# A change to a kernel

A Trainium2 kernel in raw Bass. Each change is traced through the code before it is run; then its result is given, and at the end why.

## The inputs

From the reference program:

~~~python
kernel_name = 'mk_gnn_preln_d2_gnn_r64_96c50f'
~~~

The reference program's inputs, by name, type and shape:

~~~text
x: float32 [50000, 128]
src: int32 [12500]
dst: int32 [12500]
edge_attr_128: float32 [12500, 128]
edge_weight1: float32 [12500, 1]
L0_gnn_W_in: float32 [128, 128]
L0_gnn_b_in: float32 [128]
L0_gnn_Wq: float32 [2, 128, 128]
L0_gnn_bq: float32 [2, 128]
L0_gnn_Wk: float32 [2, 128, 128]
L0_gnn_bk: float32 [2, 128]
L0_gnn_Wv: float32 [2, 128, 128]
L0_gnn_bv: float32 [2, 128]
L0_gnn_We: float32 [2, 1, 128]
L0_gnn_Wskip: float32 [2, 128, 128]
L0_gnn_bskip: float32 [2, 128]
L0_gnn_Wbeta: float32 [2, 384, 1]
L0_gnn_bn_gamma: float32 [2, 128]
L0_gnn_bn_beta: float32 [2, 128]
L1_gnn_u: float32 [64, 128]
L1_gnn_W1a: float32 [256, 256]
L1_gnn_b1a: float32 [256]
L1_gnn_W1b: float32 [256, 128]
L1_gnn_b1b: float32 [128]
L1_gnn_W2a: float32 [384, 256]
L1_gnn_b2a: float32 [256]
L1_gnn_W2b: float32 [256, 128]
L1_gnn_b2b: float32 [128]
~~~

## The kernel

This version passes the check below. Parts that the changes do not touch are left out, as marked.

~~~python
from collections import namedtuple
from contextlib import ExitStack, contextmanager
import concourse.bass as bass
from concourse import mybir
ALU = mybir.AluOpType
ACT = mybir.ActivationFunctionType
F32 = mybir.dt.float32
I32 = mybir.dt.int32
NODES, EDGES, D, HEADS, LAYERS = 50000, 12500, 128, 4, 2
HD = D // HEADS
TILE, TILES = 125, 4
CH = TILE * TILES
NCHUNK, ECHUNK = NODES // CH, EDGES // CH
# ... lines 14 to 16 left out
MAPW = 16
# ... lines 18 to 21 left out
def made(k):
    return k + AHEAD + 1
def pipeline(eng, n, unroll, stages, peel=0):
    head = max(lag for lag, _ in stages) + peel
    turns = (n - head) // unroll
    def peeled(t):
        for lag, stage in stages:
            if 0 <= t - lag < n:
                stage(t - lag, (t - lag) % unroll, (t - lag) // unroll)
    for t in range(head):
        peeled(t)
    with eng.Fori(0, turns) as i:
        for s in range(unroll):
            for lag, stage in stages:
                d = head + s - lag
                stage(unroll * i + d, d % unroll, i + d // unroll)
    for t in range(head + unroll * turns, n + head - peel):
        peeled(t)
@contextmanager
def phase(nc, name):
    sems, begin = [], []
    def sem(n, at=0):
        sems.append(nc.alloc_semaphore(f"{name}_{n}"))
# ... lines 45 to 62 left out
def hold(sp, seen, sem, value):
    sp.wait_ge(sem, value)
    sp.sem_inc(seen, 1)
def rows_of(table, row0):
    return table[bass.ds(row0, CH), :].rearrange("(p j) f -> p (j f)", j=TILES)
def cols_of(table, col0):
    return table[:, bass.ds(col0, CH)]
def move_rows(eng, out, in_, sem, n=16):
    eng.dma_start(out[0:SPLIT], in_[0:SPLIT]).then_inc(sem, n)
    eng.dma_start(out[SPLIT:TILE], in_[SPLIT:TILE]).then_inc(sem, n)
def flat(buf, q):
    return buf[:, q].rearrange("p j f -> p (j f)")
# ... lines 75 to 80 left out
def prepare(nc, a, w, scratch):
    with phase(nc, "prep") as ph, nc.Block() as block:
        loaded, ones_made, pool_made = ph.count("loaded"), ph.count("ones_made"), ph.count("pool_made")
# ... lines 84 to 100 left out
        ps = ph.ps("small")
# ... lines 102 to 229 left out
def to_rows(pe, ps, t, ident, ordered, sem):
    for j in range(TILES):
        last = pe.transpose(ps[0:TILE, j * D:(j + 1) * D], tile_cols(t, j, ordered), ident[:])
    last.then_inc(sem, 1)
def dense_first(nc, a, w, scratch):
    U = 4
    with phase(nc, "first") as ph:
        x = ph.sb("x", [TILE, U, TILES, D])
        xn = ph.sb("xn", [TILE, 2, TILES, D])
# ... lines 239 to 241 left out
        rstd = ph.sb("rstd", [TILE, 2, TILES])
        nb = ph.sb("nb", [TILE, 2, TILES])
        h0 = ph.sb("h0", [128, 2, CH])
        h1 = ph.sb("h1", [128, U, CH])
        sig = ph.sb("sig", [128, 2, CH])
# ... lines 247 to 249 left out
        psX = [ph.ps(f"psX{s}") for s in range(2)]
        psZ = [ph.ps(f"psZ{s}") for s in range(2)]
        x_loaded = ph.loaded("x_loaded", U)
        h1_stored, y_stored = ph.stored("h1_stored", U), ph.stored("y_stored", U)
        names = "stats seen aggr eps rstd nb xn xT h0 w_in h1 xz sig y ystats".split()
        m = Group(**{n: ph.stage(n + "_made") for n in names})
        with nc.Block() as block:
            @block.sync
            def _(sp):
# ... lines 259 to 262 left out
                def store_h(k, q, r):
                    hold(sp, ph.seen, m.h1, made(k))
                    sp.dma_start(cols_of(scratch.hT, k * CH), h1[:, q]).then_inc(h1_stored[q], 16)
                def store_y(k, q, r):
# ... lines 267 to 273 left out
            def _(dve):
                def stats(k, q, r):
# ... lines 276 to 278 left out
                def aggr(k, q, r):
# ... lines 280 to 282 left out
                def bias(k, q, r):
# ... lines 284 to 286 left out
                def make_h1(k, q, r):
# ... lines 288 to 291 left out
                def make_y(k, q, r):
# ... lines 293 to 297 left out
                def ystats(k, q, r):
# ... lines 299 to 302 left out
            def _(pool):
                def make_rstd(k, q, r):
# ... lines 305 to 311 left out
            def _(pe):
                def turn(k, q, r):
# ... lines 314 to 320 left out
                def skip(k, q, r):
# ... lines 322 to 327 left out
            def _(act):
                def make_xn(k, q, r):
# ... lines 330 to 336 left out
                def make_sig(k, q, r):
                    act.wait_ge(m.xz, made(k))
                    act.wait_ge(m.y, made(k - 2))
                    act.activation(sig[:, q % 2], psZ[q % 2][:, 0:CH], ACT.Sigmoid, bias=w.gate_b[:, 0:1]).then_inc(m.sig, 1)
                pipeline(act, NCHUNK, U, [(0, make_xn), (1, make_h0), (4, make_sig)])
def batch_norm_params(nc, w, l):
    with phase(nc, f"bn{l}") as ph, nc.Block() as block:
# ... lines 344 to 350 left out
        def _(dve):
# ... lines 352 to 371 left out
            after(dve.tensor_tensor(tmp[:, 6:7], tmp[:, 1:2], w.bn[:, 0:1], ALU.mult))
            after(dve.tensor_tensor(w.bn[:, 1:2], w.beta[:, l:l + 1], tmp[:, 6:7], ALU.subtract))
# ... lines 374 to 377 left out
def dense_second(nc, a, w, scratch):
    U = 4
    with phase(nc, "second") as ph:
        yin = ph.sb("yin", [128, U, CH])
        hin = ph.sb("hin", [128, U, CH])
        act1 = ph.sb("act1", [128, 2, CH])
        h2 = ph.sb("h2", [128, U, CH])
        rows = ph.sb("rows", [TILE, U, TILES, D])
        sig = ph.sb("sig", [128, 2, CH])
        y = ph.sb("y", [128, U, CH])
        psR = [ph.ps(f"psR{s}") for s in range(2)]
# ... lines 389 to 396 stand in the diff
            def _(sp):
                ph.start(sp)
                def load(k, q, r):
                    hold(sp, ph.seen, m.bn, made(k - U))
# ... lines 401 to 409 stand in the diff
                    sp.dma_start(dst[0:SPLIT], flat(rows, q)[0:SPLIT]).then_inc(rows_stored[q], 16)
                    sp.dma_start(dst[SPLIT:TILE], flat(rows, q)[SPLIT:TILE]).then_inc(rows_stored2[q], 16)
# ... lines 412 to 419 stand in the diff
            def _(act):
                def bn(k, q, r):
                    act.wait_ge(y_loaded[q], 16 * r + 16)
                    act.wait_ge(m.h2, made(k - 2))
                    act.activation(act1[:, q % 2], yin[:, q], ACT.Relu, bias=w.bn[:, 1:2], scale=w.bn[:, 0:1]).then_inc(m.bn, 1)
                def make_rows(k, q, r):
                    act.wait_ge(m.turned, made(k))
                    act.wait_ge(rows_stored[q], 16 * r + 16)
                    act.wait_ge(rows_stored2[q], 16 * r + 16)
                    act.copy(flat(rows, q), psR[q % 2][0:TILE]).then_inc(m.rows, 1)
                def make_sig(k, q, r):
# ... lines 431 to 443 stand in the diff
                    dve.wait_ge(m.sig, made(k))
                    dve.wait_ge(m.ystats, made(k - U))
                    dve.wait_ge(y_stored[q], 16 * r + 16)
                    dve.scalar_tensor_tensor(out=y[:, q], in0=psX[q % 2][:, 0:CH], scalar=w.bskip[:, 1:2],
                                             in1=sig[:, q % 2], op0=ALU.add, op1=ALU.mult).then_inc(m.y, 1)
# ... lines 449 to 455 stand in the diff
                    pe.wait_ge(m.h2, made(k))
                    pe.wait_ge(m.rows, made(k - 2))
                    to_rows(pe, psR[q % 2], h2[:, q], w.ident, False, m.turned)
                def skip(k, q, r):
# ... lines 460 to 474 stand in the diff
        st = ph.sb("st", [TILE, 4, TILES, 6])
        mv = ph.sb("mv", [TILE, 4, TILES, 2])
        ve = ph.sb("ve", [TILE, 4, TILES])
        rstd = ph.sb("rstd", [TILE, 4, TILES])
        nb = ph.sb("nb", [TILE, 4, TILES])
        g = ph.sb("g", [128, 2, CH])
        hid = ph.sb("hid", [128, 2, 2, CH])
        o = ph.sb("o", [TILE, 4, TILES, D])
# ... lines 483 to 492 stand in the diff
            def _(sp):
                ph.start(sp)
                def load(k, q, r):
# ... lines 496 to 506 stand in the diff
                    dst = rows_of(scratch.x1, k * CH)
                    sp.dma_start(dst[0:SPLIT], flat(x1, q)[0:SPLIT]).then_inc(x1_stored[q], 16)
                    sp.dma_start(dst[SPLIT:TILE], flat(x1, q)[SPLIT:TILE]).then_inc(x1_stored2[q], 16)
                def store_o(k, q, r):
                    q4 = q % 4
                    hold(sp, ph.seen, m.o, made(k))
# ... lines 513 to 519 stand in the diff
                for q in range(4):
                    for sems in (o_stored, o_stored2):
                        sp.wait_ge(sems[q], 16 + 16 * len(range(q, NCHUNK, 4)))
            @block.scalar
            def _(act):
# ... lines 525 to 531 stand in the diff
                    act.wait_ge(m.xT, made(k - 2))
                    norm_relu(act, xn[:, q % 2], x1[:, q], rstd[:, q % 4], nb[:, q % 4], m.xn)
                def make_g(k, q, r):
                    act.wait_ge(m.xT, made(k))
                    act.wait_ge(m.hidden, made(k - 2))
                    act.activation(g[:, q % 2], psT[q % 2][:, 0:CH], ACT.Identity).then_inc(m.g, 1)
                def make_hid0(k, q, r):
# ... lines 539 to 547 stand in the diff
                    pool.tensor_tensor(ve[:, q % 4], mv[:, q % 4, :, 1], w.eps[0:TILE, 0:TILES], ALU.add).then_inc(m.eps, 1)
                    pool.wait_ge(m.eps, made(k))
                    pool.tensor_tensor(rstd[:, q % 4], ve[:, q % 4], w.power[0:TILE, 0:TILES], ALU.pow).then_inc(m.rstd, 1)
                def add_bias(k, q, r):
# ... lines 552 to 574 stand in the diff
                    norm_stats(dve, x1[:, q], st[:, q % 4], m.stats)
                def aggr(k, q, r):
                    dve.wait_ge(m.stats, made(k))
                    dve.wait_ge(m.xn, made(k - 4))
                    norm_aggr(dve, st[:, q % 4], mv[:, q % 4], m.seen, m.aggr)
                def bias(k, q, r):
                    dve.wait_ge(m.rstd, made(k))
                    dve.wait_ge(m.xn, made(k - 4))
                    norm_bias(dve, nb[:, q % 4], mv[:, q % 4], rstd[:, q % 4], m.nb)
                def make_hid1(k, q, r):
                    dve.wait_ge(m.hidden, made(k))
                    dve.wait_ge(m.o_ps, made(k - 2))
                    dve.tensor_scalar(hid[:, q % 2, 1], psH[1][:, 0:CH], w.b2u[:, 1:2], 0.0, ALU.add, ALU.max).then_inc(m.hid1, 1)
                def make_o(k, q, r):
                    q4, r4 = q % 4, 2 * r + q // 4
                    dve.wait_ge(m.o_ps, made(k))
                    dve.wait_ge(m.x1b, made(k))
# ... lines 592 to 604 stand in the diff
                    to_T(pe, psT[q % 2], xn[:, q % 2], w.ident, m.xT)
                def hidden(k, q, r):
                    pe.wait_ge(m.g, made(k))
                    pe.wait_ge(m.hid0, made(k - 1))
                    pe.wait_ge(m.hid1, made(k - 1))
                    for h in range(2):
                        last = pe.matmul(psH[h][:, 0:CH], w.W2a[:, 0, h * 128:(h + 1) * 128], g[:, q % 2], start=True, stop=True)
                    last.then_inc(m.hidden, 1)
                def output(k, q, r):
                    pe.wait_ge(m.hid0, made(k))
                    pe.wait_ge(m.hid1, made(k))
                    pe.wait_ge(m.o, made(k - 2))
                    for j in range(TILES):
                        for h in range(2):
# ... lines 619 to 625 stand in the diff
    return scratch.dst_pad[0:1, bass.ds(col0, CH + 2)].to_broadcast([128, CH + 2])
def index_slot(table, e0):
    return table[bass.ds(e0, CH)].rearrange("(p j) -> p j", j=TILES)
def gather(pool, seen, rows, table, index, sem):
    pool.sem_inc(seen, 1)
    for j in range(TILES):
        pool.indirect_dma_start(rows[:, j], None, table, bass.IndirectOffsetOnAxis(index[:, j:j + 1], 0),
                                bounds_check=table.shape[0] - 1, oob_is_err=False).then_inc(sem, 16)
def scatter_ends(pool, seen, table, rows, index, sem):
    pool.sem_inc(seen, 1)
    for j in range(TILES):
        pool.indirect_dma_start(table, bass.IndirectOffsetOnAxis(index[:, j:j + 1], 0), rows[:, j], None,
                                bounds_check=table.shape[0] - 1, oob_is_err=False).then_inc(sem, 16)
def edge_first(nc, a, w, scratch):
    U = 4
    N2 = 2 * TILES
    with phase(nc, "efirst") as ph:
# ... lines 643 to 645 left out
        xn = ph.sb("xn", [TILE, 2, N2, D])
# ... lines 647 to 649 left out
        rstd = ph.sb("rstd", [TILE, U, N2])
        nb = ph.sb("nb", [TILE, U, N2])
# ... lines 652 to 654 left out
        cont = ph.sb("cont", [128, 2, CH])
# ... lines 656 to 659 left out
        sig = ph.sb("sig", [128, CH])
        yw = ph.sb("yw", [128, U, CH])
        ywn = ph.sb("ywn", [128, CH])
        psT = [ph.ps(f"psT{s}") for s in range(2)]
        psW = [ph.ps(f"psW{s}") for s in range(2)]
        psX, psZ = ph.ps("psX"), ph.ps("psZ")
        idx_loaded, win_loaded = ph.loaded("idx_loaded", U), ph.loaded("win_loaded", U)
        moved = ph.loaded("moved", U)
        xd_stored, hd_stored, hs_stored, yw_stored = (ph.stored(n, U) for n in ("xd_stored", "hd_stored", "hs_stored", "yw_stored"))
        names = "stats aggr_seen aggr eps rstd nb xn xT h0 w_in h1d h1s xz sig yw cont begun cnt rcnt ywn ywstats init"
        m = Group(**{n: ph.stage(n + "_made") for n in names.split()})
        per = 16 * 3 * TILES
        with nc.Block() as block:
            @block.sync
            def _(sp):
                ph.start(sp)
                def load(k, q, r):
                    hold(sp, ph.seen, m.stats, made(k - U))
                    sp.dma_start(di[:, q], index_slot(a["dst"], k * CH)).then_inc(idx_loaded[q], 16)
                    sp.dma_start(si[:, q], index_slot(a["src"], k * CH)).then_inc(idx_loaded[q], 16)
# ... lines 680 to 685 stand in the diff
                    hold(sp, ph.seen, moved[q], per * r + per)
                    move_rows(sp, rows_of(scratch.xd, k * CH), x[:, q, 0:TILES].rearrange("p j f -> p (j f)"), xd_stored[q])
                def store_h(k, q, r):
                    hold(sp, ph.seen, m.h1d, made(k))
                    sp.dma_start(cols_of(scratch.hdT, k * CH), h1[:, q, 0]).then_inc(hd_stored[q], 16)
                    hold(sp, ph.seen, m.h1s, made(k))
                    sp.dma_start(cols_of(scratch.hsT, k * CH), h1[:, q, 1]).then_inc(hs_stored[q], 16)
                def store_y(k, q, r):
                    hold(sp, ph.seen, m.yw, made(k))
                    sp.dma_start(cols_of(scratch.ywT, k * CH), yw[:, q]).then_inc(yw_stored[q], 16)
# ... lines 696 to 702 stand in the diff
                    sp.wait_ge(xd_stored[q], 16 + 32 * n)
                    for sems in (hd_stored, hs_stored, yw_stored, rcnt_stored):
                        sp.wait_ge(sems[q], 16 + 16 * n)
            @block.gpsimd
            def _(pool):
                def fetch(k, q, r):
                    pool.wait_ge(idx_loaded[q], 64 * r + 64)
                    pool.wait_ge(m.xn, made(k - U))
                    pool.wait_ge(xd_stored[q], 32 * r + 16)
                    gather(pool, ph.seen, x[:, q, 0:TILES], a["x"], di[:, q], moved[q])
                    gather(pool, ph.seen, x[:, q, TILES:N2], a["x"], si[:, q], moved[q])
                    scatter_ends(pool, ph.seen, scratch.node_map, er[:, q], ei[:, q], moved[q])
                def make_rstd(k, q, r):
                    pool.wait_ge(m.aggr, made(k))
                    pool.wait_ge(m.xn, made(k - U))
# ... lines 718 to 724 stand in the diff
                dve.memset(cnt[:, U - 1, CH - 1:CH], 0.0).then_inc(m.init, 1)
                dve.wait_ge(m.init, made(0))
                def stats(k, q, r):
                    dve.wait_ge(moved[q], per * r + per)
                    dve.wait_ge(m.aggr, made(k - U))
                    norm_stats(dve, x[:, q], st[:, q], m.stats)
                def aggr(k, q, r):
                    dve.wait_ge(m.stats, made(k))
                    dve.wait_ge(m.xn, made(k - U))
                    norm_aggr(dve, st[:, q], mv[:, q], m.aggr_seen, m.aggr)
                def bias(k, q, r):
                    dve.wait_ge(m.rstd, made(k))
                    dve.wait_ge(m.xn, made(k - U))
                    norm_bias(dve, nb[:, q], mv[:, q], rstd[:, q], m.nb)
                def make_h1(k, q, r):
                    dve.wait_ge(m.w_in, made(k))
                    dve.wait_ge(m.xz, made(k - U))
# ... lines 742 to 745 left out
                def make_cont(k, q, r):
                    dve.wait_ge(win_loaded[q], 16 * r + 16)
                    dve.wait_ge(m.ywn, made(k - 2))
                    dve.tensor_tensor(cont[:, q % 2], win[:, q, 2:CH + 2], win[:, q, 1:CH + 1], ALU.is_equal).then_inc(m.cont, 1)
                def count(k, q, r):
# ... lines 751 to 753 left out
                    dve.tensor_tensor_scan(cnt[:, q], begun[:], ones[:], cnt[:, (q - 1) % U, CH - 1:CH], ALU.mult, ALU.add).then_inc(m.cnt, 1)
# ... lines 755 to 757 left out
                def make_yw(k, q, r):
                    dve.wait_ge(m.sig, made(k))
                    dve.wait_ge(yw_stored[q], 16 * r + 16)
                    dve.scalar_tensor_tensor(out=yw[:, q], in0=psX[:, 0:CH], scalar=w.bskip[:, 0:1],
                                             in1=sig[:], op0=ALU.add, op1=ALU.mult).then_inc(m.yw, 1)
                    dve.wait_ge(m.yw, made(k))
                    dve.wait_ge(m.cont, made(k))
                    dve.wait_ge(m.ywstats, made(k - 1))
# ... lines 766 to 772 stand in the diff
                    pe.wait_ge(m.xn, made(k))
                    pe.wait_ge(m.h0, made(k - 1))
                    for j in range(N2):
                        last = pe.transpose(psT[j // TILES][:, (j % TILES) * TILE:(j % TILES + 1) * TILE], xn[:, q % 2, j], w.ident[0:TILE, 0:TILE])
                    last.then_inc(m.xT, 1)
                def first(k, q, r):
                    pe.wait_ge(m.h0, made(k))
# ... lines 780 to 783 left out
                def skip(k, q, r):
                    pe.wait_ge(m.h1d, made(k))
                    pe.wait_ge(m.yw, made(k - 1))
                    pe.matmul(psZ[:, 0:CH], w.gate_h[:, 0], h1[:, q, 0], start=True, stop=True)
                    pe.matmul(psX[:, 0:CH], w.Wskip[:, 0], h1[:, q, 0], start=True, stop=True).then_inc(m.xz, 1)
                pipeline(pe, ECHUNK, U, [(0, turn), (0, first), (0, skip)])
            @block.scalar
            def _(act):
                def make_xn(k, q, r):
                    act.wait_ge(m.nb, made(k))
# ... lines 794 to 800 left out
                def make_sig(k, q, r):
                    act.wait_ge(m.xz, made(k))
                    act.wait_ge(m.yw, made(k - 1))
                    act.activation(sig[:], psZ[:, 0:CH], ACT.Sigmoid, bias=w.gate_b[:, 0:1]).then_inc(m.sig, 1)
                pipeline(act, ECHUNK, U, [(0, make_xn), (0, make_h0), (0, make_sig)])
def map_sources(nc, a, scratch):
    U = 4
    with phase(nc, "map") as ph:
        si = ph.sb("si", [TILE, U, TILES], I32)
        rows = ph.sb("rows", [TILE, U, TILES, MAPW], I32)
        sr = ph.sb("sr", [TILE, U, TILES], I32)
        idx_loaded = ph.loaded("idx_loaded", U)
        moved, stored = ph.loaded("moved", U), ph.stored("stored", U)
        taken = ph.stage("taken")
        per = 16 * TILES
        with nc.Block() as block:
            @block.sync
            def _(sp):
# ... lines 819 to 822 left out
                def store(k, q, r):
# ... lines 824 to 829 left out
            def _(pool):
                def fetch(k, q, r):
# ... lines 832 to 842 left out
def attention(nc, a, w, scratch, l):
    U = 4
    with phase(nc, f"att{l}") as ph:
        hd, hs = ph.sb("hd", [128, U, CH]), ph.sb("hs", [128, U, CH])
# ... lines 847 to 849 left out
        cont, apart = ph.sb("cont", [128, U, CH + 1]), ph.sb("apart", [128, 2, CH])
# ... lines 851 to 855 left out
        yn = ph.sb("yn", [128, U, CH])
        psQ, psK, psA, psX, psZ = (ph.ps(n) for n in ("psQ", "psK", "psA", "psX", "psZ"))
# ... lines 858 to 862 left out
        with nc.Block() as block:
            @block.sync
            def _(sp):
# ... lines 866 to 873 left out
                def store(k, q, r):
# ... lines 875 to 880 left out
            def _(pe):
# ... lines 882 to 895 left out
                def skip(k, q, r):
# ... lines 897 to 949 left out
            def _(dve):
# ... lines 951 to 976 left out
                def sums(k, q, r):
# ... lines 978 to 986 left out
                    dve.tensor_tensor_scan(den[:, s], keep[:, s], ee[:, s, 1], den[:, p, CH - 1:CH], ALU.mult, ALU.add).then_inc(m.den, 1)
# ... lines 988 to 990 left out
                    dve.tensor_tensor_scan(num[:, s], keep[:, s], pv[:, s], num[:, p, CH - 1:CH], ALU.mult, ALU.add).then_inc(m.num, 1)
                def combine(k, q, r):
                    s = q % 2
                    dve.wait_ge(m.xz, made(k))
                    dve.wait_ge(m.o, made(k))
                    dve.scalar_tensor_tensor(out=dx[:, s], in0=psX[:, 0:CH], scalar=w.bskip[:, l:l + 1], in1=o[:, s],
# ... lines 997 to 999 left out
                    dve.scalar_tensor_tensor(out=gx[:, s], in0=th[:, s], scalar=1.0, in1=dx[:, s], op0=ALU.add, op1=ALU.mult).then_inc(m.gx, 1)
                    dve.wait_ge(m.gx, made(k))
                    dve.scalar_tensor_tensor(out=y[:, s], in0=gx[:, s], scalar=0.5, in1=o[:, s], op0=ALU.mult, op1=ALU.add).then_inc(m.y, 1)
                    dve.wait_ge(m.y, made(k))
                    dve.wait_ge(yn_stored[q], 16 * r + 16)
                    dve.wait_ge(m.ystats, made(k - U))
                    dve.scalar_tensor_tensor(out=yn[:, q], in0=cont[:, q, 1:CH + 1], scalar=-1.0, in1=y[:, s], op0=ALU.add, op1=ALU.mult).then_inc(m.yn, 1)
                    dve.wait_ge(m.yn, made(k))
# ... lines 1008 to 1031 stand in the diff
            def _(sp):
                ph.start(sp)
                def load(k, q, r):
                    hold(sp, ph.seen, last_of_slot, made(k - U))
                    hold(sp, ph.seen, m.hn, made(k - U))
                    sp.dma_start(yn[:, q], cols_of(scratch.ydT, col(k))).then_inc(in_loaded[q], 16)
                    sp.dma_start(hd[:, q], cols_of(scratch.hdT, col(k))).then_inc(in_loaded[q], 16)
                    sp.dma_start(win[:, q], edge_window(scratch, col(k))).then_inc(in_loaded[q], 16)
                    if l == 0:
                        sp.dma_start(yw[:, q], cols_of(scratch.ywT, col(k))).then_inc(in_loaded[q], 16)
                    else:
                        sp.dma_start(flat(xd, q), rows_of(scratch.xd, col(k))).then_inc(in_loaded[q], 16)
                def store(k, q, r):
                    hold(sp, ph.seen, m.hn, made(k))
# ... lines 1046 to 1117 stand in the diff
        si = ph.sb("si", [TILE, U, TILES], I32)
        rows = ph.sb("rows", [TILE, U, TILES, D])
        hs = ph.sb("hs", [128, U, CH])
        psT = [ph.ps(f"psT{s}") for s in range(2)]
        idx_loaded = ph.loaded("idx_loaded", U)
        moved, stored = ph.loaded("moved", U), ph.stored("stored", U)
        m = Group(xT=ph.stage("xT_made"), hs=ph.stage("hs_made"))
        per = 16 * TILES
        with nc.Block() as block:
            @block.sync
            def _(sp):
                ph.start(sp)
                def load(k, q, r):
                    hold(sp, ph.seen, m.xT, made(k - U))
                    sp.dma_start(si[:, q], index_slot(scratch.src_row, k * CH)).then_inc(idx_loaded[q], 16)
                def store(k, q, r):
                    hold(sp, ph.seen, m.hs, made(k))
                    sp.dma_start(cols_of(scratch.hsT, k * CH), hs[:, q]).then_inc(stored[q], 16)
# ... lines 1136 to 1139 left out
            def _(pool):
                def fetch(k, q, r):
# ... lines 1142 to 1146 left out
            def _(pe):
                def turn(k, q, r):
# ... lines 1149 to 1153 left out
            def _(act):
                def copy(k, q, r):
                    act.wait_ge(m.xT, made(k))
                    act.wait_ge(stored[q], 16 * r + 16)
                    act.activation(by_edge(hs[:, q]), by_tile(psT[q % 2]), ACT.Identity).then_inc(m.hs, 1)
                pipeline(act, ECHUNK, U, [(0, copy)])
def edge_last(nc, a, w, scratch, out):
    U = 4
    N2 = 2 * TILES
    with phase(nc, "elast") as ph:
# ... lines 1164 to 1167 left out
        xn = ph.sb("xn", [TILE, 2, N2, D])
# ... lines 1169 to 1171 left out
        rstd, nb = ph.sb("rstd", [TILE, 2, N2]), ph.sb("nb", [TILE, 2, N2])
# ... lines 1173 to 1175 left out
        cont = ph.sb("cont", [128, U, CH])
# ... lines 1177 to 1185 left out
        idx_loaded, in_loaded, x_loaded = (ph.loaded(n, U) for n in ("idx_loaded", "in_loaded", "x_loaded"))
# ... lines 1187 to 1191 left out
        with nc.Block() as block:
# ... lines 1193 to 1209 left out
            def _(pool):
                def fetch(k, q, r):
# ... lines 1212 to 1214 left out
                def make_rstd(k, q, r):
# ... lines 1216 to 1221 left out
                def add_bias(k, q, r):
# ... lines 1223 to 1237 left out
            def _(dve):
                dve.memset(tot[:, 1, CH - 1:CH], 0.0).then_inc(m.init, 1)
                dve.wait_ge(m.init, made(0))
                def stats(k, q, r):
# ... lines 1242 to 1245 left out
                def count(k, q, r):
# ... lines 1247 to 1251 left out
                def bias(k, q, r):
# ... lines 1253 to 1271 left out
                def output(k, q, r):
# ... lines 1273 to 1279 left out
            def _(pe):
                def turn(k, q, r):
# ... lines 1282 to 1293 left out
                def output(k, q, r):
# ... lines 1295 to 1308 left out
                def hidden(k, q, r):
# ... lines 1310 to 1326 left out
            def _(act):
                def make_xn(k, q, r):
# ... lines 1329 to 1331 left out
                def make_g(k, q, r):
# ... lines 1333 to 1353 left out
def program(nc, a, out):
    dram = lambda n, s, d=F32: nc.dram_tensor(n, s, d, kind="Internal").ap()
    scratch = Group(
# ... lines 1357 to 1359 left out
        hT=dram("hT", (128, NODES)), yT=dram("yT", (128, NODES)),
        h2=dram("h2_rows", (NODES + EDGES, D)), x1=dram("x1_rows", (NODES + EDGES, D)),
        xd=dram("xd_rows", (EDGES, D)), x1d=dram("x1d_rows", (EDGES, D)),
        hdT=dram("hdT", (128, EDGES)), hsT=dram("hsT", (128, EDGES)), ydT=dram("ydT", (128, EDGES)),
        ywT=dram("ywT", (128, EDGES)), rcntT=dram("rcntT", (128, EDGES)))
    with ExitStack() as ctx:
        sb = lambda n, s, d=F32: ctx.enter_context(nc.sbuf_tensor(n, s, d))
        L = LAYERS
        w = Group(
            W_in=sb("W_in", [128, D]), Wq=sb("Wq", [128, L, D]), Wk=sb("Wk", [128, L, D]), Wv=sb("Wv", [128, L, D]),
            Wskip=sb("Wskip", [128, L, D]), We=sb("We", [1, L, D]), gate_h=sb("gate_h", [128, L, D]),
# ... lines 1371 to 1374 left out
            gate_b=sb("gate_b", [128, L]), gate_bh=sb("gate_bh", [128, L]), b1a=sb("b1a", [128, 2]),
            b1b=sb("b1b", [128, 1]), b2u=sb("b2u", [128, 2]), b2b=sb("b2b", [TILE, D]),
            power=sb("power", [128, 2 * TILES]), eps=sb("eps", [128, 2 * TILES]), two=sb("two", [128, 1]),
            ystats=sb("ystats", [128, 6 * NCHUNK]), ends=sb("ends", [128, 6 * ECHUNK]), wends=sb("wends", [128, 6 * ECHUNK]),
            bn=sb("bn", [128, 2]))
# ... lines 1380 to 1411 left out
~~~

## The check

Each version is built for the chip and then run in the instruction-level simulator with its race detector on. The run must end, and the outputs must be finite and agree with the reference within bounds. A version can fail by a data race, a semaphore race, a deadlock, NaN or inf, wrong values, a read of memory that it has not written, or a refusal by the build. The simulator fills memory that was never written with NaN and refuses most reads of bytes that still belong to an earlier tile.

## Change 1, to the kernel above

~~~diff
--- before.py
+++ after.py
@@ -389,8 +389,7 @@
         psX = [ph.ps(f"psX{s}") for s in range(2)]
         psZ = [ph.ps(f"psZ{s}") for s in range(2)]
         y_loaded, h_loaded = ph.loaded("y_loaded", U), ph.loaded("h_loaded", U)
-        h2_stored, rows_stored, y_stored = (ph.stored(n, U) for n in ("h2_stored", "rows_stored", "y_stored"))
-        rows_stored2 = ph.stored("rows_stored2", U)
+        rows_stored, rows_stored2, y_stored = (ph.stored(n, U) for n in ("rows_stored", "rows_stored2", "y_stored"))
         m = Group(**{n: ph.stage(n + "_made") for n in "bn h2 turned rows xz sig y ystats".split()})
         with nc.Block() as block:
             @block.sync
@@ -401,9 +400,6 @@
                     sp.dma_start(yin[:, q], cols_of(scratch.yT, k * CH)).then_inc(y_loaded[q], 16)
                     hold(sp, ph.seen, m.h2, made(k - U))
                     sp.dma_start(hin[:, q], cols_of(scratch.hT, k * CH)).then_inc(h_loaded[q], 16)
-                def store_h(k, q, r):
-                    hold(sp, ph.seen, m.h2, made(k))
-                    sp.dma_start(cols_of(scratch.hT, k * CH), h2[:, q]).then_inc(h2_stored[q], 16)
                 def store_rows(k, q, r):
                     hold(sp, ph.seen, m.rows, made(k))
                     dst = rows_of(scratch.h2, k * CH)
@@ -412,8 +408,8 @@
                 def store_y(k, q, r):
                     hold(sp, ph.seen, m.y, made(k))
                     sp.dma_start(cols_of(scratch.yT, k * CH), y[:, q]).then_inc(y_stored[q], 16)
-                pipeline(sp, NCHUNK, U, [(0, load), (5, store_h), (6, store_rows), (7, store_y)])
-                for sems in (h2_stored, rows_stored, rows_stored2, y_stored):
+                pipeline(sp, NCHUNK, U, [(0, load), (6, store_rows), (7, store_y)])
+                for sems in (rows_stored, rows_stored2, y_stored):
                     for q in range(U):
                         sp.wait_ge(sems[q], 16 + 16 * (NCHUNK // U))
             @block.scalar
@@ -431,13 +427,12 @@
                     act.wait_ge(m.xz, made(k))
                     act.wait_ge(m.y, made(k - 2))
                     act.activation(sig[:, q % 2], psZ[q % 2][:, 0:CH], ACT.Sigmoid, bias=w.gate_b[:, 1:2]).then_inc(m.sig, 1)
-                pipeline(act, NCHUNK, U, [(0, bn), (2, make_rows), (2, make_sig)])
+                pipeline(act, NCHUNK, U, [(3, make_sig), (0, bn), (3, make_rows)])
             @block.vector
             def _(dve):
                 def make_h2(k, q, r):
                     dve.wait_ge(m.bn, made(k))
                     dve.wait_ge(h_loaded[q], 16 * r + 16)
-                    dve.wait_ge(h2_stored[q], 16 * r + 16)
                     dve.wait_ge(m.xz, made(k - U))
                     dve.tensor_tensor(h2[:, q], act1[:, q % 2], hin[:, q], ALU.add).then_inc(m.h2, 1)
                 def make_y(k, q, r):
@@ -449,7 +444,7 @@
                 def ystats(k, q, r):
                     dve.wait_ge(m.y, made(k))
                     dve.bn_stats(w.ystats[:, bass.ds(k * 6, 6)], y[:, q]).then_inc(m.ystats, 1)
-                pipeline(dve, NCHUNK, U, [(0, make_h2), (3, make_y), (4, ystats)])
+                pipeline(dve, NCHUNK, U, [(1, make_h2), (4, make_y), (5, ystats)])
             @block.tensor
             def _(pe):
                 def turn(k, q, r):
@@ -460,15 +455,13 @@
                     pe.wait_ge(m.y, made(k - 2))
                     pe.matmul(psZ[q % 2][:, 0:CH], w.gate_h[:, 1], h2[:, q], start=True, stop=True)
                     pe.matmul(psX[q % 2][:, 0:CH], w.Wskip[:, 1], h2[:, q], start=True, stop=True).then_inc(m.xz, 1)
-                pipeline(pe, NCHUNK, U, [(0, turn), (0, skip)])
+                pipeline(pe, NCHUNK, U, [(2, skip), (2, turn)])
 def dense_last(nc, a, w, scratch, out):
     U = 8
     with phase(nc, "last") as ph:
         yin = ph.sb("yin", [128, 4, CH])
-        hin = ph.sb("hin", [128, 4, CH])
-        xin = ph.sb("xin", [TILE, 4, TILES, D])
+        hin, xin, xh = (ph.sb(n, [TILE, 4, TILES, D]) for n in ("hin", "xin", "xh"))
         act1 = ph.sb("act1", [128, 2, CH])
-        h3 = ph.sb("h3", [128, 2, CH])
         x1 = ph.sb("x1", [TILE, 8, TILES, D])
         x1b = ph.sb("x1b", [TILE, 8, TILES, D])
         xn = ph.sb("xn", [TILE, 2, TILES, D])
@@ -483,10 +476,10 @@
         psR, psT = ([ph.ps(f"{n}{s}") for s in range(2)] for n in ("psR", "psT"))
         psH = [ph.ps(f"psH{h}") for h in range(2)]
         psO = [ph.ps(f"psO{s}") for s in range(2)]
-        y_loaded, h_loaded, x_loaded = (ph.loaded(n, 4) for n in ("y_loaded", "h_loaded", "x_loaded"))
+        y_loaded, x_loaded = ph.loaded("y_loaded", 4), ph.loaded("x_loaded", 4)
         x1_stored, x1_stored2 = ph.stored("x1_stored", 8), ph.stored("x1_stored2", 8)
         o_stored, o_stored2 = ph.stored("o_stored", 4), ph.stored("o_stored2", 4)
-        names = "bn h3 turned x1 x1b stats seen aggr eps rstd nb xn xT g hidden hid0 hid1 o_ps o"
+        names = "bn xh turned x1 x1b stats seen aggr eps rstd nb xn xT g hidden hid0 hid1 o_ps o"
         m = Group(**{n: ph.stage(n + "_made") for n in names.split()})
         with nc.Block() as block:
             @block.sync
@@ -496,11 +489,8 @@
                     q4, r4 = q % 4, 2 * r + q // 4
                     hold(sp, ph.seen, m.bn, made(k - 4))
                     sp.dma_start(yin[:, q4], cols_of(scratch.yT, k * CH)).then_inc(y_loaded[q4], 16)
-                    hold(sp, ph.seen, m.h3, made(k - 4))
-                    sp.dma_start(hin[:, q4], cols_of(scratch.hT, k * CH)).then_inc(h_loaded[q4], 16)
-                def load_x(k, q, r):
-                    q4 = q % 4
-                    hold(sp, ph.seen, m.x1, made(k - 4))
+                    hold(sp, ph.seen, m.xh, made(k - 4))
+                    move_rows(sp, flat(hin, q4), rows_of(scratch.h2, k * CH), x_loaded[q4])
                     move_rows(sp, flat(xin, q4), rows_of(a["x"], k * CH), x_loaded[q4])
                 def store_x1(k, q, r):
                     hold(sp, ph.seen, m.x1, made(k))
@@ -513,7 +503,7 @@
                     dst = rows_of(out, k * CH)
                     sp.dma_start(dst[0:SPLIT], flat(o, q4)[0:SPLIT]).then_inc(o_stored[q4], 16)
                     sp.dma_start(dst[SPLIT:TILE], flat(o, q4)[SPLIT:TILE]).then_inc(o_stored2[q4], 16)
-                pipeline(sp, NCHUNK, U, [(0, load), (2, load_x), (8, store_x1), (16, store_o)])
+                pipeline(sp, NCHUNK, U, [(0, load), (7, store_x1), (15, store_o)])
                 for q in range(8):
                     for sems in (x1_stored, x1_stored2):
                         sp.wait_ge(sems[q], 16 + 16 * len(range(q, NCHUNK, 8)))
@@ -525,7 +515,7 @@
                 def bn(k, q, r):
                     q4, r4 = q % 4, 2 * r + q // 4
                     act.wait_ge(y_loaded[q4], 16 * r4 + 16)
-                    act.wait_ge(m.h3, made(k - 2))
+                    act.wait_ge(m.turned, made(k - 2))
                     act.activation(act1[:, q % 2], yin[:, q4], ACT.Relu, bias=w.bn[:, 1:2], scale=w.bn[:, 0:1]).then_inc(m.bn, 1)
                 def make_xn(k, q, r):
                     act.wait_ge(m.nb, made(k))
@@ -539,9 +529,14 @@
                     act.wait_ge(m.hidden, made(k))
                     act.wait_ge(m.o_ps, made(k - 2))
                     act.activation(hid[:, q % 2, 0], psH[0][:, 0:CH], ACT.Relu, bias=w.b2u[:, 0:1]).then_inc(m.hid0, 1)
-                pipeline(act, NCHUNK, U, [(10, make_hid0), (6, make_xn), (0, bn), (8, make_g)])
+                pipeline(act, NCHUNK, U, [(9, make_hid0), (5, make_xn), (0, bn), (7, make_g)])
             @block.gpsimd
             def _(pool):
+                def add_h2(k, q, r):
+                    q4, r4 = q % 4, 2 * r + q // 4
+                    pool.wait_ge(x_loaded[q4], 64 * r4 + 64)
+                    pool.wait_ge(m.x1, made(k - 4))
+                    pool.tensor_tensor(xh[:, q4], xin[:, q4], hin[:, q4], ALU.add).then_inc(m.xh, 1)
                 def make_rstd(k, q, r):
                     pool.wait_ge(m.aggr, made(k))
                     pool.wait_ge(m.xn, made(k - 4))
@@ -552,23 +547,17 @@
                     pool.wait_ge(m.x1, made(k))
                     pool.wait_ge(m.o, made(k - 8))
                     pool.tensor_tensor(x1b[:, q], x1[:, q], w.b2b[:].rearrange("p (o f) -> p o f", o=1).to_broadcast([TILE, TILES, D]), ALU.add).then_inc(m.x1b, 1)
-                pipeline(pool, NCHUNK, U, [(0, make_rstd), (2, add_bias)])
+                pipeline(pool, NCHUNK, U, [(0, add_h2), (3, make_rstd), (5, add_bias)])
             @block.vector
             def _(dve):
-                def make_h3(k, q, r):
-                    q4, r4 = q % 4, 2 * r + q // 4
-                    dve.wait_ge(m.bn, made(k))
-                    dve.wait_ge(h_loaded[q4], 16 * r4 + 16)
-                    dve.wait_ge(m.turned, made(k - 2))
-                    dve.tensor_tensor(h3[:, q % 2], act1[:, q % 2], hin[:, q4], ALU.add).then_inc(m.h3, 1)
                 def make_x1(k, q, r):
-                    q4, r4 = q % 4, 2 * r + q // 4
+                    q4 = q % 4
                     dve.wait_ge(m.turned, made(k))
-                    dve.wait_ge(x_loaded[q4], 32 * r4 + 32)
+                    dve.wait_ge(m.xh, made(k))
                     dve.wait_ge(x1_stored[q], 16 * r + 16)
                     dve.wait_ge(x1_stored2[q], 16 * r + 16)
                     dve.wait_ge(m.x1b, made(k - 8))
-                    dve.tensor_tensor(flat(x1, q), psR[q % 2][0:TILE], flat(xin, q4), ALU.add).then_inc(m.x1, 1)
+                    dve.tensor_tensor(flat(x1, q), psR[q % 2][0:TILE], flat(xh, q4), ALU.add).then_inc(m.x1, 1)
                 def stats(k, q, r):
                     dve.wait_ge(m.x1, made(k))
                     dve.wait_ge(m.aggr, made(k - 4))
@@ -592,13 +581,13 @@
                     dve.wait_ge(o_stored[q4], 16 * r4 + 16)
                     dve.wait_ge(o_stored2[q4], 16 * r4 + 16)
                     dve.tensor_tensor(flat(o, q4), psO[q % 2][0:TILE], flat(x1b, q), ALU.add).then_inc(m.o, 1)
-                pipeline(dve, NCHUNK, U, [(10, make_hid1), (5, bias), (3, make_x1), (12, make_o), (3, stats), (1, make_h3), (3, aggr)])
+                pipeline(dve, NCHUNK, U, [(9, make_hid1), (4, bias), (2, make_x1), (11, make_o), (2, stats), (2, aggr)])
             @block.tensor
             def _(pe):
                 def turn(k, q, r):
-                    pe.wait_ge(m.h3, made(k))
+                    pe.wait_ge(m.bn, made(k))
                     pe.wait_ge(m.x1, made(k - 2))
-                    to_rows(pe, psR[q % 2], h3[:, q % 2], w.ident, False, m.turned)
+                    to_rows(pe, psR[q % 2], act1[:, q % 2], w.ident, False, m.turned)
                 def turn_back(k, q, r):
                     pe.wait_ge(m.xn, made(k))
                     pe.wait_ge(m.g, made(k - 2))
@@ -619,7 +608,7 @@
                             last = pe.matmul(psO[q % 2][0:TILE, j * D:(j + 1) * D], tile_cols(hid[:, q % 2, h], j, False), w.W2b[:, h],
                                              start=(h == 0), stop=(h == 1))
                     last.then_inc(m.o_ps, 1)
-                pipeline(pe, NCHUNK, U, [(2, turn), (9, hidden), (7, turn_back), (11, output)])
+                pipeline(pe, NCHUNK, U, [(1, turn), (8, hidden), (6, turn_back), (10, output)])
 def by_edge(t):
     return t.rearrange("f (p j) -> f j p", j=TILES)
 def edge_window(scratch, col0):
@@ -680,6 +669,7 @@
                     sp.dma_start(ei[:, q], index_slot(scratch.end_index, k * CH)).then_inc(idx_loaded[q], 16)
                     sp.dma_start(er[:, q].rearrange("p j w -> p (j w)"), scratch.edge_row[bass.ds(k * CH, CH), :].rearrange(
                         "(p j) w -> p (j w)", j=TILES)).then_inc(idx_loaded[q], 16)
+                def load_window(k, q, r):
                     hold(sp, ph.seen, m.begun, made(k - U))
                     sp.dma_start(win[:, q], edge_window(scratch, k * CH)).then_inc(win_loaded[q], 16)
                 def store_x(k, q, r):
@@ -696,7 +686,7 @@
                 def store_rcnt(k, q, r):
                     hold(sp, ph.seen, m.rcnt, made(k))
                     sp.dma_start(cols_of(scratch.rcntT, k * CH), rcnt[:, q]).then_inc(rcnt_stored[q], 16)
-                pipeline(sp, ECHUNK, U, [(0, load), (2, store_x), (3, store_h), (3, store_rcnt), (3, store_y)])
+                pipeline(sp, ECHUNK, U, [(0, load), (2, load_window), (2, store_x), (5, store_h), (5, store_rcnt), (5, store_y)])
                 for q in range(U):
                     n = len(range(q, ECHUNK, U))
                     sp.wait_ge(moved[q], per * n)
@@ -718,7 +708,7 @@
                     pool.tensor_tensor(ve[:, q], mv[:, q, :, 1], w.eps[0:TILE, 0:N2], ALU.add).then_inc(m.eps, 1)
                     pool.wait_ge(m.eps, made(k))
                     pool.tensor_tensor(rstd[:, q], ve[:, q], w.power[0:TILE, 0:N2], ALU.pow).then_inc(m.rstd, 1)
-                pipeline(pool, ECHUNK, U, [(0, fetch), (1, make_rstd)])
+                pipeline(pool, ECHUNK, U, [(2, make_rstd), (0, fetch)])
             @block.vector
             def _(dve):
                 dve.memset(ones[:], 1.0)
@@ -766,7 +756,7 @@
                     dve.scalar_tensor_tensor(out=ywn[:], in0=cont[:, q % 2], scalar=-1.0, in1=yw[:, q], op0=ALU.add, op1=ALU.mult).then_inc(m.ywn, 1)
                     dve.wait_ge(m.ywn, made(k))
                     dve.bn_stats(w.wends[:, bass.ds(k * 6, 6)], ywn[:]).then_inc(m.ywstats, 1)
-                pipeline(dve, ECHUNK, U, [(1, bias), (0, stats), (0, aggr), (1, make_h1), (1, make_cont), (1, count), (1, make_yw)])
+                pipeline(dve, ECHUNK, U, [(0, stats), (0, aggr), (2, bias), (3, make_h1), (3, make_cont), (3, count), (3, make_yw)])
             @block.tensor
             def _(pe):
                 def turn(k, q, r):
@@ -1008,24 +998,24 @@
                     dve.bn_stats(w.ends[:, bass.ds(k * 6, 6)], yn[:, q]).then_inc(m.ystats, 1)
                 pipeline(dve, ECHUNK, U, [(0, product), (3, combine), (0, maximum), (1, sums)])
 def edge_update(nc, a, w, scratch, l):
-    U = 2
+    U = 6
     with phase(nc, f"upd{l}") as ph:
         yn, hd, yw = (ph.sb(n, [128, U, CH]) for n in ("yn", "hd", "yw"))
         xd = ph.sb("xd", [TILE, U, TILES, D])
         win = ph.sb("win", [128, U, CH + 2], I32)
         cont = ph.sb("cont", [128, U, CH])
-        yb, act1, hn = (ph.sb(n, [128, U, CH]) for n in ("yb", "act1", "hn"))
-        actw, hw, sig, yw2, ywn = (ph.sb(n, [128, U, CH]) for n in ("actw", "hw", "sig", "yw2", "ywn"))
+        yb, act1, actw, sig, yw2, ywn = (ph.sb(n, [128, 2, CH]) for n in ("yb", "act1", "actw", "sig", "yw2", "ywn"))
+        hn, hw = ph.sb("hn", [128, U, CH]), ph.sb("hw", [128, U, CH])
         rows = ph.sb("rows", [TILE, U, TILES, D])
-        psR = [ph.ps(f"psR{s}") for s in range(U)]
-        psX = [ph.ps(f"psX{s}") for s in range(U)]
-        psZ = [ph.ps(f"psZ{s}") for s in range(U)]
+        psR = [ph.ps(f"psR{s}") for s in range(2)]
+        psX = [ph.ps(f"psX{s}") for s in range(2)]
+        psZ = [ph.ps(f"psZ{s}") for s in range(2)]
         in_loaded = ph.loaded("in_loaded", U)
         hn_stored, rows_stored = ph.stored("hn_stored", U), ph.stored("rows_stored", U)
         names = "cont yb bn hn turned rows bnw hw xz sig yw2 ywn ywstats init"
         m = Group(**{n: ph.stage(n + "_made") for n in names.split()})
         table = scratch.h2 if l == 0 else scratch.x1
-        last_of_slot = m.ywstats if l == 0 else m.rows
+        last_of_slot = m.hw if l == 0 else m.rows
         col = lambda k: (ECHUNK - 1) * CH - k * CH
         with nc.Block() as block:
             @block.sync
@@ -1046,72 +1036,73 @@
                     sp.dma_start(cols_of(scratch.hdT, col(k)), hn[:, q]).then_inc(hn_stored[q], 16)
                     hold(sp, ph.seen, m.rows, made(k))
                     move_rows(sp, rows_of(table, NODES + (ECHUNK - 1) * CH - k * CH), flat(rows, q), rows_stored[q])
-                pipeline(sp, ECHUNK, U, [(0, load), (1, store)])
+                pipeline(sp, ECHUNK, U, [(0, load), (5, store)])
                 for q in range(U):
                     sp.wait_ge(hn_stored[q], 16 + 16 * len(range(q, ECHUNK, U)))
                     sp.wait_ge(rows_stored[q], 16 + 32 * len(range(q, ECHUNK, U)))
             @block.vector
             def _(dve):
-                dve.memset(yb[:, U - 1, 0:1], 0.0).then_inc(m.init, 1)
+                dve.memset(yb[:, 1, 0:1], 0.0).then_inc(m.init, 1)
                 dve.wait_ge(m.init, made(0))
                 def spread(k, q, r):
                     dve.wait_ge(in_loaded[q], 64 * r + 64)
                     dve.tensor_tensor(cont[:, q], win[:, q, 2:CH + 2], win[:, q, 1:CH + 1], ALU.is_equal).then_inc(m.cont, 1)
                     dve.wait_ge(m.cont, made(k))
                     dve.wait_ge(m.yb, made(k - 1))
-                    dve.wait_ge(m.bn, made(k - U))
-                    dve.tensor_tensor_scan(yb[:, q, ::-1], cont[:, q, ::-1], yn[:, q, ::-1], yb[:, 1 - q, 0:1],
+                    dve.wait_ge(m.bn, made(k - 2))
+                    dve.tensor_tensor_scan(yb[:, q % 2, ::-1], cont[:, q, ::-1], yn[:, q, ::-1], yb[:, 1 - q % 2, 0:1],
                                            ALU.mult, ALU.subtract).then_inc(m.yb, 1)
                 def make_h(k, q, r):
                     dve.wait_ge(m.bn, made(k))
                     dve.wait_ge(hn_stored[q], 16 * r + 16)
                     dve.wait_ge(m.turned, made(k - U))
-                    dve.tensor_tensor(hn[:, q], act1[:, q], hd[:, q], ALU.add).then_inc(m.hn, 1)
+                    dve.tensor_tensor(hn[:, q], act1[:, q % 2], hd[:, q], ALU.add).then_inc(m.hn, 1)
                     if l == 0:
                         dve.wait_ge(m.bnw, made(k))
                         dve.wait_ge(m.xz, made(k - U))
-                        dve.tensor_tensor(hw[:, q], actw[:, q], hd[:, q], ALU.add).then_inc(m.hw, 1)
-                    else:
-                        dve.wait_ge(m.turned, made(k))
-                        dve.wait_ge(rows_stored[q], 32 * r + 16)
-                        dve.tensor_tensor(flat(rows, q), psR[q][0:TILE], flat(xd, q), ALU.add).then_inc(m.rows, 1)
+                        dve.tensor_tensor(hw[:, q], actw[:, q % 2], hd[:, q], ALU.add).then_inc(m.hw, 1)
+                def make_rows(k, q, r):
+                    dve.wait_ge(m.turned, made(k))
+                    dve.wait_ge(rows_stored[q], 32 * r + 16)
+                    dve.tensor_tensor(flat(rows, q), psR[q % 2][0:TILE], flat(xd, q), ALU.add).then_inc(m.rows, 1)
                 def make_y(k, q, r):
                     dve.wait_ge(m.sig, made(k))
-                    dve.scalar_tensor_tensor(out=yw2[:, q], in0=psX[q][:, 0:CH], scalar=w.bskip[:, 1:2],
-                                             in1=sig[:, q], op0=ALU.add, op1=ALU.mult).then_inc(m.yw2, 1)
+                    dve.scalar_tensor_tensor(out=yw2[:, q % 2], in0=psX[q % 2][:, 0:CH], scalar=w.bskip[:, 1:2],
+                                             in1=sig[:, q % 2], op0=ALU.add, op1=ALU.mult).then_inc(m.yw2, 1)
                     dve.wait_ge(m.yw2, made(k))
-                    dve.scalar_tensor_tensor(out=ywn[:, q], in0=cont[:, q], scalar=-1.0, in1=yw2[:, q], op0=ALU.add, op1=ALU.mult).then_inc(m.ywn, 1)
+                    dve.scalar_tensor_tensor(out=ywn[:, q % 2], in0=cont[:, q], scalar=-1.0, in1=yw2[:, q % 2], op0=ALU.add, op1=ALU.mult).then_inc(m.ywn, 1)
                     dve.wait_ge(m.ywn, made(k))
-                    dve.bn_stats(w.wends[:, bass.ds(k * 6, 6)], ywn[:, q]).then_inc(m.ywstats, 1)
-                pipeline(dve, ECHUNK, U, [(0, spread), (0, make_h)] + [(0, make_y)] * (l == 0))
+                    dve.bn_stats(w.wends[:, bass.ds(k * 6, 6)], ywn[:, q % 2]).then_inc(m.ywstats, 1)
+                pipeline(dve, ECHUNK, U, [(0, spread), (2, make_h), (5, make_y) if l == 0 else (4, make_rows)])
             @block.scalar
             def _(act):
                 def bn(k, q, r):
                     act.wait_ge(m.yb, made(k))
-                    act.wait_ge(m.hn, made(k - U))
-                    act.activation(act1[:, q], yb[:, q], ACT.Relu, bias=w.bn[:, 1:2], scale=w.bn[:, 0:1]).then_inc(m.bn, 1)
+                    act.wait_ge(m.hn, made(k - 2))
+                    act.activation(act1[:, q % 2], yb[:, q % 2], ACT.Relu, bias=w.bn[:, 1:2], scale=w.bn[:, 0:1]).then_inc(m.bn, 1)
                     if l == 0:
-                        act.wait_ge(m.hw, made(k - U))
-                        act.activation(actw[:, q], yw[:, q], ACT.Relu, bias=w.bn[:, 1:2], scale=w.bn[:, 0:1]).then_inc(m.bnw, 1)
-                        act.wait_ge(m.xz, made(k))
-                        act.wait_ge(m.yw2, made(k - U))
-                        act.activation(sig[:, q], psZ[q][:, 0:CH], ACT.Sigmoid, bias=w.gate_b[:, 1:2]).then_inc(m.sig, 1)
-                        act.wait_ge(m.turned, made(k))
-                        act.wait_ge(rows_stored[q], 32 * r + 16)
-                        act.copy(flat(rows, q), psR[q][0:TILE]).then_inc(m.rows, 1)
-                pipeline(act, ECHUNK, U, [(0, bn)])
+                        act.wait_ge(m.hw, made(k - 2))
+                        act.activation(actw[:, q % 2], yw[:, q], ACT.Relu, bias=w.bn[:, 1:2], scale=w.bn[:, 0:1]).then_inc(m.bnw, 1)
+                def make_sig(k, q, r):
+                    act.wait_ge(m.xz, made(k))
+                    act.wait_ge(m.yw2, made(k - 2))
+                    act.activation(sig[:, q % 2], psZ[q % 2][:, 0:CH], ACT.Sigmoid, bias=w.gate_b[:, 1:2]).then_inc(m.sig, 1)
+                    act.wait_ge(m.turned, made(k))
+                    act.wait_ge(rows_stored[q], 32 * r + 16)
+                    act.copy(flat(rows, q), psR[q % 2][0:TILE]).then_inc(m.rows, 1)
+                pipeline(act, ECHUNK, U, [(4, make_sig), (1, bn)] if l == 0 else [(1, bn)])
             @block.tensor
             def _(pe):
                 def turn(k, q, r):
                     pe.wait_ge(m.hn, made(k))
-                    pe.wait_ge(m.rows, made(k - U))
-                    to_rows(pe, psR[q], hn[:, q], w.ident, True, m.turned)
+                    pe.wait_ge(m.rows, made(k - 2))
+                    to_rows(pe, psR[q % 2], hn[:, q], w.ident, True, m.turned)
                     if l == 0:
                         pe.wait_ge(m.hw, made(k))
-                        pe.wait_ge(m.yw2, made(k - U))
-                        pe.matmul(psZ[q][:, 0:CH], w.gate_h[:, 1], hw[:, q], start=True, stop=True)
-                        pe.matmul(psX[q][:, 0:CH], w.Wskip[:, 1], hw[:, q], start=True, stop=True).then_inc(m.xz, 1)
-                pipeline(pe, ECHUNK, U, [(0, turn)])
+                        pe.wait_ge(m.yw2, made(k - 2))
+                        pe.matmul(psZ[q % 2][:, 0:CH], w.gate_h[:, 1], hw[:, q], start=True, stop=True)
+                        pe.matmul(psX[q % 2][:, 0:CH], w.Wskip[:, 1], hw[:, q], start=True, stop=True).then_inc(m.xz, 1)
+                pipeline(pe, ECHUNK, U, [(3, turn)])
 def edge_sources(nc, a, w, scratch):
     U = 4
     with phase(nc, "esrc") as ph:
~~~

### Trace

Step 1, the hunks in order.
- dense_second: `h2_stored` and `store_h` go. ACT becomes sig 3, bn 0, rows 3. DVE becomes 1, 4, 5. PE becomes skip then turn, both at lag 2.
- dense_last: hin is now row-shaped and loaded from scratch.h2. xh[4] is new and h3 goes. Pool gains add_h2. x_loaded now counts 64. PE turns act1. Lags shift on every queue.
- edge_first: load_window is split off at lag 2, store_h, store_rcnt and store_y move to lag 5, pool becomes rstd 2 then fetch 0, and DVE becomes 0, 0, 2, 3.
- edge_update: U goes 2 to 6. Temporaries and PSUM use k%2. last_of_slot is m.hw for l=0. Stages split with lags on SP 0/5, DVE 0/2/5 or 4, ACT 4/1, PE 3.

Step 2, dense_second, reuse of h2. make_h2(k) now waits only `m.xz, made(k - U)`, and xz comes from skip, which PE issues before turn. Can h2(8) overwrite slot 0 while turn(4) still reads it? xz(4) alone does not cover turn(4). But make_h2(8) also waits bn(8). On ACT, trip 7 runs sig(4), bn(7), rows(4), and rows(4) waits `m.turned, made(k)`. bn(8) is issued in trip 8, after that wait, so h2(8) follows turned(4). The epilogue has the same order through the peeled trips, so the overlap cannot occur.

Step 3, dense_second, other slots. act1[k%2] is rewritten after h2(k-2), sig after y(k-2), psR after rows(k-2), and psX and psZ after y(k-2), which itself needed sig(k-2). hin is reloaded after h2(k-4). The final count is 16+16*25 on each remaining store semaphore, as NCHUNK=100. Removing the wait on h2_stored goes with removing the store that increments it.

Step 4, dense_second, a cycle? At trip T, ACT sig(T-3) needs xz(T-3), that is h2(T-3) (DVE trip T-2) and y(T-5) (DVE trip T-1). bn(T) needs h2(T-2), DVE trip T-1. rows(T-3) needs store_rows(T-7), SP trip T-1, whose preceding load(T-1) needs bn(T-5) and h2(T-5). DVE y(T-4) needs sig(T-4), ACT trip T-1, and store_y(T-8), SP trip T-1. Everything points backwards, so there is no cycle.

Step 5, dense_last, values. Formerly x1 = transpose(act1 + hT) + x. Now it is transpose(act1) + (x + h2 rows). dense_second writes the h2 rows with `rows_of(scratch.h2, k * CH)` from to_rows with ordered False, the layout used for x and x1. All 100 chunks are stored and awaited before that phase ends. The printed edge_update writes that table only from row NODES upward. The loaded data therefore exists, and the sum is the same up to rounding.

Step 6, dense_last, semaphores and slots. load issues four DMAs of 16 on x_loaded[q4]. add_h2 waits `64 * r4 + 64`, so k=0 gives 64, and k=12 (q=4, r=1, r4=3) gives 256, its fourth use. The next load on the slot holds xh(k-4), so increments of two loads never mix and both inputs have been consumed. xh[q4] is rewritten after x1(k-4). act1[k%2] is read only by turn now, and bn waits `m.turned, made(k - 2)`. add_h2 works on SBUF [125,4,128] fp32 operands, which GpSimd may use; PSUM is read by DVE. Nothing there is illegal.

Step 7, dense_last, a cycle? At trip T: ACT hid0(T-9) needs hidden(T-9) and o_ps(T-11), both PE trip T-1. xn(T-5) needs nb(T-5), DVE trip T-1. g(T-7) needs xT(T-7), PE trip T-1. DVE bias(T-4) needs rstd(T-4), pool trip T-1, where add_h2(T-1) needs load(T-1) and x1(T-5). x1(T-2) needs turned(T-2) at PE T-1, xh(T-2), and store_x1(T-10) at SP T-3. o(T-11) needs store_o(T-15) at SP trip T, whose predecessors need bn(T-4), xh(T-4), x1(T-7) and o(T-15), all already done. Pool rstd(T-3) needs aggr(T-3), DVE T-1, and x1b(T-5) needs o(T-13). No loop closes.

Step 8, edge_first. Stores lag 5 with four slots: does h1(k) starve? make_h1(k) is DVE trip k+3; the store of k-4 is SP trip k+1. Before it come load(k+1) needing stats(k-3), load_window(k-1) needing begun(k-5) and store_x(k-1) needing moved(k-1); all arise by DVE trip k-1 or from fetch(k-1). fetch(j) needs xn(j-4): nb(j-4) is DVE trip j-2, and ACT's preceding sig(j-5) needs h1 of DVE trip j-2. stats(j), trip j, comes later. bias(j-2) needs rstd(j-2), pool trip j, itself needing aggr(j-2). x is refilled after xn(k-4) and xd_stored. Window trip order is kept by begun(k-4), issued after cont(k-4) on the FIFO Vector queue. The deadlock suspicion fails. The hidden h1 lines 742 to 745 are not judged.

Step 9, edge_update, slots. k=0 reads yb[1][0:1], which `dve.memset(yb[:, 1, 0:1], 0.0)` wrote. k=1 reads yb[0], and k=6 (q=0) reads yb[1] from k=5; U is even, so parity holds. scan(k) waits bn(k-2) and yb(k-1). act1 waits hn(k-2), actw hw(k-2), sig yw2(k-2), psR rows(k-2). yn, hd, yw and win reload after hn(k-6) and hw(k-6); hw follows bnw and cont. For l=1, xd reloads after rows(k-6). hw[q] waits xz(k-6), hn[q] waits turned(k-6) and its store. The drain of hn_stored for q=0 is 16+16*5, for 24//6+1 chunks.

Step 10, cont and ywn. make_y(k) reads cont[q] in trip k+5; spread(k+6) rewrites it in trip k+6, after `dve.wait_ge(m.ywn, made(k))`. ywn[k%2] loses its indirect ywstats gate: bn_stats(k-2) reads it and ywn(k) writes it two trips later. Both are DVE instructions. In between DVE waits on m.cont, m.yb and m.hn of later trips and on `m.yw2, made(k)`, all incremented by instructions issued after bn_stats(k-2). The Trainium skill (PSUM) calls the Vector queue strict FIFO; with in-order completion those waits order the pair. This is the thinnest place.

Step 11, edge_update, a cycle? ACT trip T: sig(T-4) needs PE(T-4), needing hn(T-4) from DVE T-2 and yw2(T-6), DVE T-1. bn(T-1) needs yb(T-1), DVE T-1, and hn(T-3), DVE T-1. DVE trip T: bn(T-2) is ACT T-1, sig(T-5) ACT T-1, and for l=1 turned(T-4) needs rows(T-6). SP store(T-5) needs rows(T-5), ACT or DVE T-1. All run backwards.

Step 12, space. The edge_update buffers come to about 133,000 bytes per partition; printed weights are small beside the roughly 75 KiB left. PSUM stays at six banks, and about 32 phase semaphores are modest.

Step 13, weighing. No fault is found. The riskiest new access is the h2 rewrite past turn, closed by `act.wait_ge(m.turned, made(k))` ahead of bn on ACT; next is ywn, closed by DVE order. The forecast is a pass.

Verdict before the run: it passes the check (chance of passing: 86 in 100).

### Result

The version read memory that it had not written, or went out of bounds.

~~~text
RuntimeError: Attempt to read data for sbuf tensor second_h2 (id: 140) accessed memory that's potentially conflicting with
  - upd0_hd (line 53, 
~~~

## Trying a fix

The message, cut after `(line 53, `, reports a read of `second_h2` on bytes conflicting with `upd0_hd`, likely left from an earlier phase. In `dense_second`, `skip(k)` waits only for `m.y, made(k - 2)`, then its two matmuls read `h2[:, q]`. `PE` formerly ran `(0, turn), (0, skip)`, so the `m.h2, made(k)` wait in `turn(k)` covered `skip(k)`. The changed line `[(2, skip), (2, turn)]` puts `skip(0)` first: `made(-2)` needs no `y`, and nothing orders it after `make_h2(0)`. A lag supplies no wait. A repair must order `skip(k)` after `h2(k)`; a wait inside `skip` keeps the chosen order, where swapping the stages would undo it. The other reordered printed stages carry their own producer waits or follow them on their queue.

~~~diff
--- before.py
+++ after.py
@@ -454,4 +454,5 @@
                 def skip(k, q, r):
                     pe.wait_ge(m.y, made(k - 2))
+                    pe.wait_ge(m.h2, made(k))
                     pe.matmul(psZ[q % 2][:, 0:CH], w.gate_h[:, 1], h2[:, q], start=True, stop=True)
                     pe.matmul(psX[q % 2][:, 0:CH], w.Wskip[:, 1], h2[:, q], start=True, stop=True).then_inc(m.xz, 1)
~~~

Both matmuls of `skip(k)` now follow the write of `h2(k)`. The new wait closes no cycle: `make_h2(k)` needs `bn(k)` and `xz(k - 4)`, both independent of `skip(k)`. No count or buffer changes. Rewriting `h2` past `turn(k - 4)` still rests on `rows(k - 4)` preceding `bn(k)` on `ACT`. The remaining risk is a later phase that the stop hid. A pass is likely. Chance of passing: 88 in 100.

The patched version passed the check.

The run confirms that the wait for `h2` ahead of the matmuls ends the refused read, and that no second fault stops the program; the patched version was not run on a chip. It is a cure. From k=2 on the new wait adds no order, and the one left in `turn` is now redundant. The swapped stages and all else in the change stay. The pass also bears on the `ywn` reuse that the forecast feared, but no run tested it alone.

## Why change 1 failed

The rule that decides the case comes from the code and from the Trainium skill's overview page: engines run in parallel, and only semaphores order one after another. Before the change, `turn` stood first on the same queue, so its wait held back both readers. After it, chunks 0 and 1 had no cover. From k=2 on, y(k-2) is issued after h2(k) on DVE, so the y wait covers the read. A chip would be harmed too (not run): the gate and skip products of those two chunks could use stale bytes.

The trace in hindsight. Step 4 went wrong: "sig(T-3) needs xz(T-3), that is h2(T-3)". It assumed that xz implies h2, but `skip`, which increments `m.xz`, had no h2 wait. Step 1 recorded "PE becomes skip then turn", and no step asked what the swap did to the waits. Step 2 used the new order only for slot reuse, and step 3 listed rewrites rather than the first read. Apart from this failure, step 10 says that DVE waits on `m.hn` in `edge_update`. No printed DVE stage there does; its waits on `m.cont` and `m.yw2` are enough for that argument.

Both stages were there to read, one with the h2 wait and one without. Running PE by hand from its first stage, skip(0), would have shown a read with no producer wait. Step 13 then named the rewrite of h2 as the riskiest access, when its first read was the fault. The patched version leaves that rewrite as it was and passes, as step 2 had argued.

To carry over. When a change swaps two stages on one engine's queue, list each stage's own waits and check that the stage now first is still ordered after the write of every buffer it reads. A wait of its own, an earlier wait on its queue, or a wait that implies the write will do. Start with the first chunks, where waits on k-2 hold at once.
